# A change to a kernel

A Trainium2 kernel in raw Bass. Each change is traced through the code before it is run; then its result is given, and at the end why.

## The inputs

From the reference program:

~~~python
kernel_name = 'mk_gnn_preln_d2_gnn_r8_896af3'
_drawn_inputs = setup_inputs
def setup_inputs(seed: int=0):
    np.random.seed(seed)
    _w = jnp.asarray
    def _rec_inputs():
        import jax
        import jax.numpy as jnp
        _gk = jax.random.key(seed)
        x = -8.776e-05 + 1 * jax.random.normal(jax.random.fold_in(_gk, 1), (1250, 512), jnp.float32)
        _s = jax.random.randint(jax.random.fold_in(_gk, 2), (20000,), 0, 1250, jnp.int32)
        _d = jax.random.randint(jax.random.fold_in(_gk, 3), (20000,), 0, 1250, jnp.int32)
        _loop = jnp.arange(1250, dtype=jnp.int32)
        src = jnp.concatenate([_s, _d, _loop])
        dst = jnp.concatenate([_d, _s, _loop])
        _o = jnp.argsort(dst, stable=True)
        src = src[_o]
        dst = dst[_o]
        edge_weight = jax.random.uniform(jax.random.fold_in(_gk, 13), (41250,), jnp.float32, 0.0, 0.999998)
        return (x, src, dst, edge_weight)
    x, src, dst, edge_weight = _rec_inputs()
    def _L0_gnn_setup():
        import jax, jax.numpy as jnp
        import numpy as np
        N_NODES = 1250
        N_EDGES = 20000
        D_FEAT = 512
        OUT_CH = 512
        key = jax.random.key(seed)
        k1, k2, k3, k4 = jax.random.split(key, 4)
        x = jax.random.normal(k1, (N_NODES, D_FEAT), dtype=jnp.float32)
        edge_index = jax.random.randint(k2, (N_EDGES, 2), 0, N_NODES, dtype=jnp.int64)
        W = jax.random.normal(k3, (OUT_CH, 2 * D_FEAT), dtype=jnp.float32) / np.sqrt(2 * D_FEAT)
        b = jax.random.normal(k4, (OUT_CH,), dtype=jnp.float32) * 0.01
        return {'x': x, 'edge_index': edge_index, 'num_local_nodes': N_NODES, 'W': W, 'b': b}
    _L0_gnn_all = _L0_gnn_setup()
    _L0_gnn_in = {k: v for k, v in _L0_gnn_all.items() if k in ('W', 'b')}
    del _L0_gnn_all
    def _L1_gnn_setup():
        import jax, jax.numpy as jnp
        import numpy as np
        N_NODES = 12500
        N_EDGES = 50000
        IN_FT = 512
        OUT_FT = 512
        key = jax.random.key(seed)
        k_feat, k_ei, k_ew, k_w, k_a = jax.random.split(key, 5)
        feat = jax.random.normal(k_feat, (N_NODES, IN_FT), dtype=jnp.float32)
        edge_index = jax.random.randint(k_ei, (2, N_EDGES), 0, N_NODES, dtype=jnp.int64)
        edge_weight = jax.random.uniform(k_ew, (N_EDGES,), dtype=jnp.float32)
        bound = float(np.sqrt(6.0 / (IN_FT + OUT_FT)))
        W = jax.random.uniform(k_w, (OUT_FT, IN_FT), dtype=jnp.float32, minval=-bound, maxval=bound)
        alpha = jnp.array(0.25, dtype=jnp.float32)
        return {'feat': feat, 'edge_index': edge_index, 'edge_weight': edge_weight, 'num_nodes': N_NODES, 'W': W, 'alpha': alpha}
    _L1_gnn_all = _L1_gnn_setup()
    _L1_gnn_in = {k: v for k, v in _L1_gnn_all.items() if k in ('W', 'alpha')}
    del _L1_gnn_all
    return {'x': x, 'src': src, 'dst': dst, 'edge_weight': edge_weight, 'L0_gnn_W': _L0_gnn_in['W'], 'L0_gnn_b': _L0_gnn_in['b'], 'L1_gnn_W': _L1_gnn_in['W'], 'L1_gnn_alpha': _L1_gnn_in['alpha']}
def setup_inputs(seed=0):
    import zlib
    import numpy as np
    out = dict(_drawn_inputs(seed))
    spreads = {}
    factors = {'L0_gnn_b': 3.811}
    for name, (base, spread) in spreads.items():
        noise = np.random.default_rng([zlib.crc32(name.encode()), seed]).standard_normal(out[name].shape)
        drawn = base * np.exp(spread * noise) if base else spread * noise
        out[name] = jnp.asarray(drawn.astype(out[name].dtype))
    for name, factor in factors.items():
        out[name] = (out[name] * factor).astype(out[name].dtype)
    return out
~~~

## The kernel

This version passes the check below. Parts that the changes do not touch are left out, as marked.

~~~python
from contextlib import ExitStack
import concourse.bass as bass
from concourse import mybir
ALU = mybir.AluOpType
ACT = mybir.ActivationFunctionType
AX = mybir.AxisListType
F32 = mybir.dt.float32
F32R = mybir.dt.float32r
BF16 = mybir.dt.bfloat16
F16 = mybir.dt.float16
I32 = mybir.dt.int32
U16 = mybir.dt.uint16
P = 128
N = 1250
D = 512
E = 41250
BN = 125
NBLK = N // BN
NBKT = NBLK * NBLK
EROWS = 125
ECOLS = E // EROWS
TILE = 128
GRP = 4
SPREADS = 2
PAIR = 2
# ... lines 26 to 31 left out
NT = MIXC + PURE
AGRP = MGRP + NGRP
# ... lines 34 to 36 left out
TABLE_FIELDS = 2
# ... lines 38 to 42 left out
CHUNK = 66
NCHUNK = ECOLS // CHUNK
PICK = 7
NPICK = -(-NBKT // PICK)
HCOLS = 11
KINDS = ["AADADADADAVDADAADADADAADADADVADAD" * 2] * (NCHUNK - 1) + ["DAADVADADAV" * 6]
PE_COLS = [(k, c) for k in range(NCHUNK) for c in range(CHUNK) if KINDS[k][c] != "D"]
DMA_COLS = [(k, c) for k in range(NCHUNK) for c in range(CHUNK) if KINDS[k][c] == "D"]
FIRST = [sum(at < k for at, _ in PE_COLS) for k in range(NCHUNK + 1)]
ACT_BEFORE = [sum(KINDS[k][c] == "A" for k, c in PE_COLS[:q]) for q in range(len(PE_COLS))]
DVE_BEFORE = [sum(KINDS[k][c] == "V" for k, c in PE_COLS[:q]) for q in range(len(PE_COLS))]
BATCH = 14
BATCHES_OF = [range(k * BATCH, len(DMA_COLS), 2 * BATCH) for k in range(2)]
SENT = [sum(min(BATCH, len(DMA_COLS) - n) for n in BATCHES_OF[k]) for k in range(2)]
# ... lines 57 to 64 stand in the diff
HI_AT, LOW_AT, LO_AT = (19, 23), (23, 26), (27, 29)
UNROLL = 4
TURNS = (NGRP - 4) // UNROLL
REST = 2 + TURNS * UNROLL
KC = D // P
# ... lines 70 to 76 left out
def build(nc, x, src, dst, edge_weight, w0, b0, w1, alpha, out):
    rows_dram = nc.dram_tensor("edge_rows", [2, AGRP, GRP * P], BF16).ap()
    table_dram = nc.dram_tensor("edge_table", [1 + P * NT, TABLE_FIELDS], F32).ap()
    with ExitStack() as top:
        def sb(name, shape, dt, scope=top, side="left"):
            return scope.enter_context(nc.sbuf_tensor(name, shape, dt, side=side))
        def sem(name):
            return top.enter_context(nc.semaphore(name))
# ... lines 85 to 106 left out
        with ExitStack() as early:
            w_in = sb("w_in", [P, KC, 2 * D], F32, early, "right")
            zeros = sb("zeros", [P, NT, TABLE_FIELDS], F32, early, "right")
            def early_sb(name, shape, dt):
                return sb(name, shape, dt, early, "right")
            ones = early_sb("ones", [P, P], F32)
            before = early_sb("before", [P, P], F32)
# ... lines 114 to 118 left out
            zt = early_sb("zt", [EROWS, NBKT], F32)
            tiles_of = early_sb("tiles_of", [EROWS, NBKT], F32)
            tiles_to = early_sb("tiles_to", [EROWS, NBKT], F32)
            tile_base = early_sb("tile_base", [EROWS, NBKT], F32)
            slot_base = early_sb("slot_base", [EROWS, NBKT], F32)
            both = early_sb("both", [EROWS, NMIX], F32)
            own_mix = early_sb("own_mix", [NBKT, NBP * NBLK, 2], F32)
# ... lines 126 to 131 stand in the diff
            by_group = early_sb("by_group", [EROWS, ECOLS // HCOLS, NBLK, HCOLS], BF16)
        scope_ab = ExitStack()
        a_hi = sb("a_hi", [BN, NBLK * D], F32R, scope_ab, "right")
        a_lo = sb("a_lo", [BN, NBLK * D], F32R, scope_ab, "right")
        b_hi = sb("b_hi", [BN, NBLK * D], F32R, scope_ab, "right")
        b_lo = sb("b_lo", [BN, NBLK * D], F32R, scope_ab, "right")
        with ExitStack() as scope:
            def sb1(name, shape, dt, where=scope):
                return sb(name, shape, dt, where)
# ... lines 141 to 153 left out
            with ExitStack() as ranks:
                hot = sb1("hot", [EROWS + 3, NBKT, CHUNK], BF16, ranks)
            with ExitStack() as back:
# ... lines 157 to 159 left out
                started = sb1("started", [NBKT, PURE], F32, back)
                odd = sb1("odd", [P, MIXC], F32, back)
                spare_d = sb1("spare_d", [P, NT], F32, back)
            hot_room = sb1("hot_room", [P, NBKT * CHUNK], BF16)
# ... lines 164 to 178 stand in the diff
            lane = sb1("lane", [EROWS, 2, CHUNK], F32)
            row_no = sb1("row_no", [EROWS, ECOLS], I32)
            mix_no = sb1("mix_no", [EROWS, ECOLS], F32)
# ... lines 182 to 188 stand in the diff
            psum = scope.enter_context(nc.psum_tensor("psum1", [P, 8, 512], F32))
            code_ps = psum[:, 0, 0:NT]
            weight_ps = psum[:, 1, 0:NT]
            hist_ps = psum[0:HCOLS * NBLK, 0, 0:HCOLS * NBLK]
# ... lines 193 to 200 stand in the diff
            dst_in = sem("dst_in")
            weight_in = sem("weight_in")
            x_in = [sem(f"x_in{part}") for part in range(2)]
# ... lines 204 to 221 left out
            base_col = sem("base_col")
            base_out = sem("base_out")
            table_coef = sem("table_coef")
            started_ready = sem("started_ready")
            tables_ps = sem("tables_ps")
            counted = sem("counted")
            count_out = sem("count_out")
            scan_step = sem("scan_step")
            base_rows = sem("base_rows")
            counts_in = sem("counts_in")
            upper_row = sem("upper_row")
            mix_bases = sem("mix_bases")
            upper_in = sem("upper_in")
            slot_bases = sem("slot_bases")
            rows_in = sem("rows_in")
            hot_made = sem("hot_made")
            prefixed = sem("prefixed")
            planes_clear = sem("planes_clear")
            picked = sem("picked")
# ... lines 241 to 256 left out
            ones_row_r = sem("ones_row_r")
# ... lines 258 to 266 left out
            with nc.Block() as block:
                @block.sync
                def _(sp):
                    for rows in SPLIT:
                        sp.dma_start(src_i[rows], src.rearrange("(p c) -> p c", p=EROWS)[rows]).then_inc(src_in, 16)
                    def load_x(part):
                        for rows in SPLIT:
                            sp.dma_start(S[rows, X_PARTS[part]],
                                         x.rearrange("(b p) d -> p b d", p=BN)[rows, X_PARTS[part]]).then_inc(x_in[part], 16)
                    load_x(0)
                    sp.dma_start(bias_row[:], b0.rearrange("(a d) -> a d", a=1)).then_inc(small_in, 16)
# ... lines 278 to 297 stand in the diff
                    sp.dma_start(raw.rearrange("p t f -> p (t f)"),
                                 table_dram[1:1 + P * NT].rearrange("(p t) f -> p (t f)", p=P)).then_inc(table_in, 16)
                    sp.wait_ge(table_in, 16)
                    sp.wait_ge(small_in, 32)
                @block.gpsimd
                def _(pool):
                    steps = [0]
                    def own(ins):
                        steps[0] += 1
                        ins.then_inc(pool_own, 1)
                        pool.wait_ge(pool_own, steps[0])
# ... lines 309 to 311 left out
                    pool.affine_select(out=ident[:], in_=ones[:], compare_op=ALU.is_equal, fill=0.0, base=0,
                                       pattern=[[-1, P]], channel_multiplier=1).then_inc(consts, 1)
                    own(pool.affine_select(out=before[:], in_=ones[:], compare_op=ALU.is_gt, fill=0.0, base=0,
                                           pattern=[[1, P]], channel_multiplier=-1))
                    pool.affine_select(out=before[:], in_=before[:], compare_op=ALU.is_gt, fill=1.0, base=EROWS,
                                       pattern=[[0, P]], channel_multiplier=-1).then_inc(consts, 1)
                    pool.memset(zeros[:], 0.0).then_inc(cleared, 1)
# ... lines 319 to 331 stand in the diff
                    own(pool.tensor_scalar(t3, t2, -MAGIC, -float(NBLK), ALU.add, ALU.mult))
                    own(pool.tensor_tensor(t1, n_bkt, t3, ALU.add))
                    own(pool.tensor_scalar(t2, t1, -1.0, 1.0, ALU.mult, ALU.add))
                    own(pool.tensor_scalar(src_start, t2, 0.0, None, ALU.max))
                    pool.tensor_scalar(dst_coef, src_start, -float(NBLK), 1.0, ALU.mult, ALU.add).then_inc(table_coef, 1)
                    pool.wait_ge(pairs_ready, 1)
                    pair_of, part, upper_bits = blk_a[:, 1, :], local[:, 1, :], local[:, 0, :]
# ... lines 339 to 346 left out
                    pool.tensor_scalar(fields[:].bitcast(I32)[:, :, CODE_AT], upper_bits, 65536.0, None,
                                       ALU.mult).then_inc(code_ready, 1)
# ... lines 349 to 352 left out
                    pool.tensor_tensor(fields[:, :, CODE_AT + 2], weight[:], fields[:, :, CODE_AT + 1],
                                       ALU.subtract).then_inc(fields_ready, 1)
# ... lines 355 to 357 left out
                    for r in range(2):
                        pool.dma_start(bias_r[r:r + 1, :], bias_part[r][:]).then_inc(bias_in, 16)
# ... lines 360 to 375 left out
                def _(dve):
                    steps = [0]
                    def own(ins):
                        steps[0] += 1
                        ins.then_inc(vstep, 1)
                        dve.wait_ge(vstep, steps[0])
                    def hot_of_block(k, s):
                        cols = slice(k * CHUNK, (k + 1) * CHUNK)
# ... lines 384 to 402 stand in the diff
                        dve.wait_ge(prefixed, n + 1)
                        half = PICK * (g % 2) if k == 0 else 0
                        if g == 0:
                            dve.wait_ge(planes_clear, k + 1)
                        elif k == 0:
                            dve.wait_ge(picked, n - 1)
                        else:
                            dve.wait_ge(picked, n)
                        dve.copy_predicated(planes[:, half:half + nb, :].rearrange("p b c -> p (b c)"),
                                            hot[0:EROWS, g * PICK:g * PICK + nb, :].rearrange("p b c -> p (b c)").bitcast(U16),
                                            psum[0:EROWS, 3 + n % 3, 0:nb * CHUNK]).then_inc(picked, 1)
                    def slots(k):
                        cols = slice(k * CHUNK, (k + 1) * CHUNK)
                        quotient, upper, whole, after = (planes[:, i, :] for i in range(4))
                        tile, at = tile_no[:, k % 2, :], lane[:, k % 2, :]
                        dve.wait_ge(picked, (k + 1) * NPICK)
# ... lines 419 to 432 left out
                    def column(q):
# ... lines 434 to 442 left out
                        else:
                            shape = [EROWS, PIECES, TILE]
                            dve.scalar_tensor_tensor(out=lane_piece[r][:], in0=iota[0:EROWS, 0:TILE].unsqueeze(1).to_broadcast(shape),
                                                     scalar=lane[:, k % 2, at:at + 1],
                                                     in1=fields[:, c, PIECE_AT:PIECE_AT + PIECES].unsqueeze(2).to_broadcast(shape),
                                                     op0=ALU.is_equal, op1=ALU.mult).then_inc(dve_pieces, 1)
                    def moment(b, stage):
# ... lines 450 to 459 left out
                        if stage == 3:
                            dve.scalar_tensor_tensor(out=shift[0:BN, b:b + 1], in0=mv[:, b, 0:1], scalar=-1.0,
                                                     in1=rstd[0:BN, b:b + 1], op0=ALU.mult, op1=ALU.mult).then_inc(moments, 1)
                    def low_of_h(b):
                        dve.wait_ge(hT_hi, b + 1)
                        dve.tensor_tensor(h1T[1][:, :, 0:BN], turn_ps, h1T[0][:, :, 0:BN].bitcast(F32),
                                          ALU.subtract).then_inc(hT_lo, 1)
# ... lines 467 to 497 left out
                    dve.tensor_tensor(spread_sum[:], same_blk[:].unsqueeze(2).to_broadcast(shape),
                                      by_col[:].unsqueeze(1).to_broadcast(shape), ALU.mult).then_inc(spread_done, 1)
# ... lines 500 to 520 left out
                    own(dve.scalar_tensor_tensor(out=start, in0=pair_b, scalar=float(PAIR), in1=first_of_blk,
                                                 op0=ALU.mult, op1=ALU.subtract))
                    by_blk = tile_base.rearrange("p (s d) -> p s d", s=NBLK)
                    dve.tensor_tensor(by_blk, zt.rearrange("p (s d) -> p s d", s=NBLK),
                                      start.unsqueeze(2).to_broadcast([EROWS, NBLK, NBLK]), ALU.add).then_inc(base_ready, 1)
                    dve.wait_ge(base_ready, 1)
                    dve.tensor_scalar(slot_p[:, :, 0], base_p[:, :, 0], float(TILE), None, ALU.mult)
                    dve.scalar_tensor_tensor(out=slot_p[:, :, 1], in0=base_p[:, :, 0], scalar=float(TILE),
# ... lines 529 to 538 stand in the diff
                    for s in range(6, NBLK):
                        hot_of_block(0, s)
                        if s < 8:
                            moment(0, s - 6)
                    for g in range(NPICK):
# ... lines 544 to 547 left out
                    dve.wait_ge(base_col, 1)
                    dve.tensor_copy(col_base, base_col_ps).then_inc(base_out, 1)
# ... lines 550 to 552 left out
                    for k in range(NCHUNK):
                        for i in range(FIRST[k + 1] - FIRST[k]):
# ... lines 555 to 557 left out
                            if 0 < b < NBLK and stage in MOMENTS_AT:
                                moment(b, MOMENTS_AT.index(stage))
                            b, stage = divmod(q - REST_AT, STEP)
                            if stage == 0 and 0 <= b < NBLK:
                                low_of_h(b)
                            if k + 1 < NCHUNK:
                                if i < NBLK:
# ... lines 565 to 572 stand in the diff
                                if i == SLOTS_AT:
                                    slots(k + 1)
                                    dve.wait_ge(slots_ready, k + 2)
                            elif i == 0:
                                dve.wait_ge(base_out, 1)
                                dve.tensor_scalar(started[:], iota[0:NBKT, MIXC:NT], col_base, None, ALU.is_ge).then_inc(started_ready, 1)
# ... lines 579 to 588 left out
                    dve.tensor_scalar(local_s[:], upper, -float(SHIFT_S - 1), 0.0, ALU.add, ALU.max)
                    own(dve.scalar_tensor_tensor(out=local_d[:, 0:MIXC], in0=odd[:], scalar=1.0, in1=local_d[:, 0:MIXC],
                                                 op0=ALU.add, op1=ALU.mult))
# ... lines 592 to 613 stand in the diff
                                  hot[:, g * PICK:g * PICK + nb, :].rearrange("p b c -> p (b c)"),
                                  start=True, stop=True).then_inc(prefixed, 1)
                    def place(q):
# ... lines 617 to 622 left out
                        for f in range(PIECES):
                            mm = pe.matmul(code_ps if f == 0 else weight_ps, lane_piece[r][:, f, :], hot_tile[r][:],
                                           start=(q == 0 and f < 2), stop=True, skip_group_check=True)
                        mm.then_inc(placed, 1)
                    def turn_w(i):
                        if i >= 2:
                            pe.wait_ge(w_lo, i - 1)
                        for o in range(KC):
                            mm = pe.matmul(psum[:, 6 + i % 2, o * P:(o + 1) * P], w_in[:, o, i * P:(i + 1) * P], ident[:],
                                           start=(o == 0), stop=(o == KC - 1), skip_group_check=True)
                        mm.then_inc(w_ps, 1)
                    def low_w(i):
# ... lines 635 to 648 stand in the diff
                            pe.wait_ge(hT_lo, b)
                        for c in range(KC):
                            mm = pe.transpose(turn_ps[:, c, :], h1[:, c * P:(c + 1) * P], ident[0:BN, 0:BN])
                        mm.then_inc(h_ps, 1)
                    def product(b, m, c):
                        ps = psum[0:BN, AB_BANK[m], :]
                        if c == 0:
                            if b == 0 and m == 0:
                                pe.wait_ge(w_lo, 2 * KC)
                                pe.wait_ge(ones_row_r, 1)
# ... lines 659 to 666 left out
                        mm = pe.matmul(ps, h1T[1][:, c, 0:BN], w0T[0][:, m * KC + c, :], start=False, stop=(c == KC - 1))
                        if c == KC - 1:
                            mm.then_inc(ab_ps, 1)
                    def low(b, m):
                        pe.wait_ge(ab_hi_out, b * 2 + m + 1)
                        pe.matmul(psum[0:BN, AB_BANK[m], :], minus_ident[0:BN, 0:BN],
                                  (a_hi, b_hi)[m][:, b * D:(b + 1) * D], start=False, stop=True,
                                  skip_group_check=True).then_inc(ab_low, 1)
                    pe.wait_ge(digits_ready, 2 * NBLK)
                    pe.wait_ge(grouped, 1)
                    for g in range(ECOLS // HCOLS):
                        cols = slice(g * HCOLS, (g + 1) * HCOLS)
# ... lines 679 to 701 stand in the diff
                            q = FIRST[k] + i
                            place(q)
                            for b in range(NBLK):
                                stage = q - b * STEP
                                if stage == TURN_AT:
                                    turn_h(b)
                                if PRODUCT_AT <= stage < PRODUCT_AT + 2 * KC:
                                    product(b, (stage - PRODUCT_AT) // KC, (stage - PRODUCT_AT) % KC)
# ... lines 710 to 718 stand in the diff
                            elif i == 6:
                                pe.wait_ge(started_ready, 1)
                                pe.wait_ge(table_coef, 1)
                                pe.matmul(psum[0:1, 3, 0:PURE], dst_coef, started[:], start=True, stop=True)
                                pe.matmul(psum[0:1, 4, 0:PURE], all_one, started[:], start=True, stop=True)
                                pe.matmul(psum[0:1, 5, 0:PURE // PAIR], src_start, started[:, 0:PURE:PAIR],
                                          start=True, stop=True).then_inc(tables_ps, 1)
                @block.scalar
# ... lines 727 to 742 stand in the diff
                            return
                        r = q % RING
                        c = k * CHUNK + at
                        act.wait_ge(col_hot, ACT_BEFORE[q] + 1)
                        for f in range(PIECES):
                            ins = act.activation(lane_piece[r][:, f, :], hot_lane[r][:], ACT.Copy,
                                                 scale=fields[:, c, PIECE_AT + f:PIECE_AT + f + 1])
                        ins.then_inc(act_pieces, 1)
# ... lines 751 to 753 left out
                    def out_of_psum(b, m, part, done):
                        act.copy((a_hi, b_hi, a_lo, b_lo)[2 * part + m][:, b * D:(b + 1) * D],
                                 psum[0:BN, AB_BANK[m], :]).then_inc(done, 1)
# ... lines 757 to 764 left out
                    act.copy(before_b[:], before[:]).then_inc(act_own, 1)
                    act.mul(minus_ident[:], ident[:], -1.0).then_inc(act_own, 1)
                    for v in range(NBLK):
                        act.wait_ge(digits_ready, v + 1)
                        ins = act.copy(by_group[:, :, v, :], dig_s[:, v, :].rearrange("p (g c) -> p g c", c=HCOLS))
                    ins.then_inc(grouped, 1)
# ... lines 771 to 773 left out
                    def turned_weights(pair):
                        for i in (2 * pair, 2 * pair + 1):
                            act.wait_ge(w_ps, i + 1)
                            act.copy(w0T[0][:, i, :], psum[:, 6 + i % 2, :]).then_inc(w_hi, 1)
                        for i in (2 * pair, 2 * pair + 1):
# ... lines 779 to 801 stand in the diff
                                    deviation(b)
                                if stage == NORMAL_AT:
                                    act.wait_ge(moments, 4 * b + 4)
                                    normal(b)
                                if stage == ROUND_AT:
                                    act.wait_ge(h_ps, b + 1)
                                    act.copy(h1T[0][:, :, 0:BN], turn_ps).then_inc(hT_hi, 1)
# ... lines 809 to 826 left out
        M = sb("M", [BN, NBKT, BN], F32, scope_m)
# ... lines 828 to 843 left out
        edge_ps = [psum_scope.enter_context(nc.psum_tensor(f"edge_ps{k}", [P, D], F32)) for k in range(GRP)]
        node_ps = [psum_scope.enter_context(nc.psum_tensor(f"node_ps{k}", [BN, D], F32)) for k in range(2)]
        m_ps = [psum_scope.enter_context(nc.psum_tensor(f"m_ps{h}", [BN, PAIR, 2, OHW], F32)) for h in range(2)]
# ... lines 847 to 882 left out
        psum = tail.enter_context(nc.psum_tensor("psum3", [P, 8, 512], F32))
# ... lines 884 to 913 left out
        with nc.Block() as block:
            @block.sync
            def _(sp):
                for f, row in enumerate((row_d, row_s)):
                    sp.wait_ge(rows_out, f + 1)
                    sp.dma_start(rows_dram[f], row[:]).then_inc(rows_stored[f], 16)
                for g in range(1, AGRP):
                    for f in range(2):
                        k = (g - 1) % SPREADS * 2 + f
                        if g == 1:
                            sp.wait_ge(rows_stored[f], 16)
                        if g == 2 and f == 0:
                            sp.wait_ge(first_spread, 2)
                        if g > SPREADS:
                            had = g - SPREADS
                            sp.wait_ge(squared, squares_before(had) + (f + 1 if had < NGRP else 3 - f))
                        at = row_of(g)
                        sp.dma_start(spread[k][:], rows_dram[f, at:at + 1, :].to_broadcast([BN, GRP * P])).then_inc(spread_in[k], 16)
                sp.wait_ge(edge_ready, PURE + NMIX)
                sp.dma_start(w1_in[:], w1.rearrange("(o p) i -> p o i", p=P)).then_inc(w1_loaded, 16)
                for b in range(NBLK):
                    sp.wait_ge(out_ready, b + 1)
                    for rows in SPLIT:
                        sp.dma_start(out[b * BN:(b + 1) * BN, :][rows], result[b % 2][rows]).then_inc(stored[b % 2], 16)
                for k in range(2):
                    sp.wait_ge(stored[k], 32 * (NBLK // 2))
            @block.gpsimd
            def _(pool):
# ... lines 942 to 947 left out
                def weigh(g, k, h, first=False):
# ... lines 949 to 952 left out
                    for f, part in enumerate((weight_h[:].bitcast(F32), weight_l)):
                        pool.tensor_tensor(hot_w[h][:, :, f, :], hot_d[k][:, 0, h * PAIR:(h + 1) * PAIR, :],
                                           part[:, bass.ds(g * GRP + (MIXC + h * PAIR), PAIR)].unsqueeze(2)
                                           .to_broadcast([P, PAIR, OHW]), ALU.mult).then_inc(hots_w, 1)
                def add_weights(g, h, first=False):
                    at = offsets(g, h)
                    pool.wait_ge(m_joined, g * 2 + h + 1)
                    for j in range(PAIR):
# ... lines 961 to 964 left out
                        part = M.rearrange("p b n -> p (b n)")[:, bass.ds(at[j], BN)]
                        pool.tensor_tensor(part, part, pair_w[h][:, j, 0, 0:BN], ALU.add).then_inc(m_added, 1)
# ... lines 967 to 979 left out
                def weigh_mixed(m):
# ... lines 981 to 988 left out
                    for f, part in enumerate((weight_h[:].bitcast(F32), weight_l)):
                        pool.tensor_tensor(hot_w[h][:, f], hot_d[(NGRP + u) % 2][:, :, j, :],
                                           part[:, m:m + 1].unsqueeze(2).to_broadcast([P, 2, OHW]), ALU.mult).then_inc(mix_weighed, 1)
# ... lines 992 to 997 left out
            def _(pe):
# ... lines 999 to 1004 left out
                def weights(g, k, h, first=False):
                    pe.wait_ge(hots_w, g * 4 + 2 * h + 2)
                    if not first:
                        pe.wait_ge(m_copied, g * 2 + h - 1)
                    for j in range(PAIR):
                        mm = pe.matmul(m_ps[h][:, j], hot_s[k][:, h * PAIR + j, 0:BN], hot_w[h][:, j], start=True, stop=True)
                    mm.then_inc(m_ready, 1)
# ... lines 1012 to 1047 left out
                for f, local in enumerate((local_d, local_s)):
                    for j in range(GRP):
                        mm = pe.transpose(edge_ps[f][0:AGRP, j * P:(j + 1) * P], local[:, j:NT:GRP], ident[:])
                    mm.then_inc(rows_ps, 1)
# ... lines 1052 to 1070 left out
                def edges_mixed(m):
# ... lines 1072 to 1077 left out
                    first, second, source = (slice(b * D, (b + 1) * D) for b in (2 * p, 2 * p + 1, s))
# ... lines 1079 to 1096 left out
                def weights_mixed(m):
# ... lines 1098 to 1104 left out
                    for f in range(2):
                        mm = pe.matmul(m_ps[h][:, 0], hot_s[k][:, j, 0:BN], hot_w[h][:, f], start=f == 0, stop=f == 1)
                    mm.then_inc(mix_ps, 1)
# ... lines 1108 to 1123 left out
                def turn_h(b):
# ... lines 1125 to 1127 left out
                    for c in range(KC):
                        mm = pe.transpose(psum[:, 4 + b % 2, c * BN:(c + 1) * BN], h2[b % 2][:, c * P:(c + 1) * P],
                                          ident[0:BN, 0:BN])
                    mm.then_inc(h2_ps, 1)
                def turn_w1(i):
                    for o in range(KC):
                        mm = pe.transpose(psum[:, i, o * P:(o + 1) * P], w1_in[:, o, i * P:(i + 1) * P], ident[:])
                    mm.then_inc(w1_ps, 1)
# ... lines 1136 to 1145 left out
                for b in range(NBLK):
# ... lines 1147 to 1153 left out
                    for c in range(KC):
                        if b == 0:
                            pe.wait_ge(w1_lo, c + 1)
                        mm = product(psum[0:BN, 6 + b % 2, :], [part[:, c, 0:BN] for part in h2T[b % 2]],
                                     [part[:, c, :] for part in w1T], c == 0, c == KC - 1)
                    mm.then_inc(g_ps, 1)
                for d in range(NBLK):
# ... lines 1161 to 1163 left out
                    for s in range(NBLK):
                        if d == 0:
                            pe.wait_ge(g_lo, s + 1)
                        mm = product(psum[0:BN, d % 8, :], [part[:, s, 0:BN] for part in M_d[d % 2]],
                                     [part[:, s, :] for part in G], s == 0, s == NBLK - 1)
                    mm.then_inc(out_ps, 1)
            @block.scalar
            def _(act):
# ... lines 1172 to 1177 left out
                def one_hot_of(n, hot):
                    act.wait_ge(squared, n)
                    act.activation(hot[:], square[:], ACT.Relu, bias=1.0, scale=-1.0).then_inc(turned, 1)
                def copy_weights(g, h, first=False):
# ... lines 1182 to 1184 left out
                    act.copy(pair_w[h][:], m_ps[h][:]).then_inc(m_copied, 1)
# ... lines 1186 to 1204 left out
                def next_mixed(v, j):
                    g = NGRP + v
                    n, pair, turn = squares_before(g), (g - 1) % SPREADS * 2, (g - 1) // SPREADS
# ... lines 1208 to 1496 left out
~~~

## The check

Each version is built for the chip and then run in the instruction-level simulator with its race detector on. The run must end, and the outputs must be finite and agree with the reference within bounds. A version can fail by a data race, a semaphore race, a deadlock, NaN or inf, wrong values, a read of memory that it has not written, or a refusal by the build. The simulator fills memory that was never written with NaN and refuses most reads of bytes that still belong to an earlier tile. The race detector takes semaphore waits and drains, with what follows from them, as order. Queue order serves between TensorE's matmuls and transposes, except in the row-tile case below; on another engine it does not order a compute instruction's write after an earlier compute instruction's read, whatever the distance. It also counts as data races, when nothing orders them, two engines on one PSUM bank and 32-partition quadrant, reads included; two matmuls from different row tiles of one tiling mode into one bank and quadrant; and two Pool instructions in which different Q7 cores both read or both write the same 16 partitions, the cores being counted from each operand's start partition. A wait on an engine's compute instruction covers its earlier compute instructions. Most reads of SBUF or PSUM bytes last written under another tensor's name are refused, padding included.

## Change 1, to the kernel above

~~~diff
--- before.py
+++ after.py
@@ -57,8 +57,6 @@
 SPLIT = (slice(0, 112), slice(112, BN))
 X_PARTS = (slice(0, 2), slice(2, NBLK))
 BASES_AT, PREFIX_AT, PICK_AT, SLOTS_AT = 4, 9, 14, 30
-WEIGHTS_AMONG = [1, 2, 4, 5, 7, 8, 10, 11]
-COUNT_BACK, COPY_BACK = 7, 3
 STEP = 16
 MOMENTS_AT, STD_AT = (2, 3, 11, 12), 4
 NORMAL_AT, TURN_AT, ROUND_AT, REST_AT, PRODUCT_AT = 2, 5, 8, 12, 13
@@ -126,6 +124,9 @@
             base_up = early_sb("base_up", [NBKT, CHUNK], BF16)
             blk_small = early_sb("blk_small", [EROWS, 6, NBLK], F32)
             ones_row = early_sb("ones_row", [EROWS, NBKT], F32)
+            first_two = early_sb("first_two", [P, P], F32)
+            keep = early_sb("keep", [NBKT, ECOLS], BF16)
+            counts_out = early_sb("counts_out", [NBLK, NCHUNK, NBLK, CHUNK], BF16)
             own_base = early_sb("own_base", [NBKT, NBKT], F32)
             bias_row = early_sb("bias_row", [1, D], F32)
             bias_part = [sb(f"bias_{part}", [1, D], F32R, early, "right") for part in ("hi", "lo")]
@@ -164,15 +165,13 @@
             weight_all = raw[:, :, W_AT]
             iota = sb1("iota", [P, NT + 1], F32)
             minus_ident = sb1("minus_ident", [P, P], F32R)
-            ones_r = sb1("ones_r", [2, P], F32R)
+            ones_r = sb1("ones_r", [P, P], F32R)
             before_b = sb1("before_b", [P, P], BF16)
-            keep = sb1("keep", [NBKT, CHUNK + 1], BF16)
-            counts_out = sb1("counts_out", [NBLK, NBLK, CHUNK], BF16)
-            counts = sb1("counts", [NBKT, CHUNK + 2], BF16)
-            running = [sb1(f"running{k}", [NBKT, CHUNK + 1], F32) for k in range(2)]
-            base_hi = sb1("base_hi", [NBKT, CHUNK], BF16)
-            base_lo = sb1("base_lo", [NBKT, CHUNK], BF16)
-            bases_at = sb1("bases_at", [NBKT, 2], F32)
+            counts = sb1("counts", [NBKT, ECOLS], BF16)
+            running = sb1("running", [NBKT, ECOLS + 1], F32)
+            base_hi = sb1("base_hi", [NBKT, ECOLS], BF16)
+            base_lo = sb1("base_lo", [NBKT, ECOLS], BF16)
+            mix_at = sb1("mix_at", [NBKT, 1], F32)
             planes = sb1("planes", [EROWS, 2 * PICK, CHUNK], F32)
             slot = sb1("slot", [EROWS, CHUNK], F32)
             tile_no = sb1("tile_no", [EROWS, 2, CHUNK], F32)
@@ -182,7 +181,7 @@
             in_mix = sb1("in_mix", [EROWS, CHUNK], BF16)
             bkt_small = sb1("bkt_small", [NBKT, 8], F32)
             w0T = [sb1(f"w0T_{part}", [P, 2 * KC, D], F32R) for part in ("hi", "lo")]
-            bias_r = sb1("bias_r", [2, D], F32R)
+            bias_r = sb1("bias_r", [P, D], F32R)
             n_bkt, t1, t2, t3, src_start, col_base, dst_coef, all_one = (bkt_small[:, i:i + 1] for i in range(8))
             h1 = sb1("h1", [BN, D], F32)
             h1T = [sb1(f"h1T_{part}", [P, KC, BN + 1], F32R) for part in ("hi", "lo")]
@@ -193,8 +192,9 @@
             total_ps = psum[0:EROWS, 1, 0:NBKT]
             base_col_ps = psum[0:NBKT, 1, 128:129]
             HALF = CHUNK // 2
+            COUNT_BANKS = ((4, 5), (0, 2), (6, 7), (4, 5), (0, 2))
             def count_ps(k):
-                return [psum[0:NBLK, bank, 0:HALF * NBLK] for bank in ((0, 2) if k == 1 else (4, 5))]
+                return [psum[0:NBLK, bank, 0:HALF * NBLK] for bank in COUNT_BANKS[k]]
             turn_ps = psum[:, 2, 0:KC * BN].rearrange("p (c n) -> p c n", c=KC)
             AB_BANK = (7, 6)
             src_in = sem("src_in")
@@ -278,20 +278,23 @@
                     sp.dma_start(alpha_t[:], alpha.rearrange("(a d) -> a d", a=1).to_broadcast([P, 1])).then_inc(small_in, 16)
                     def counts_by_bucket(k):
                         sp.wait_ge(count_out, k + 1)
-                        if k > 0:
-                            sp.wait_ge(scan_step, k)
-                        sp.dma_start(counts[:, 2:CHUNK + 2], counts_out[:]).then_inc(counts_in, 16)
+                        sp.dma_start(counts[:, k * CHUNK:(k + 1) * CHUNK], counts_out[:, k]).then_inc(counts_in, 16)
+                    def rows_of_bases(k):
+                        for r, part in enumerate((base_hi, base_lo)):
+                            sp.wait_ge(base_rows, 2 * min(k, 1) + r + 1)
+                            if k > 0 and r == 0:
+                                sp.wait_ge(picked, k * NPICK)
+                            sp.dma_start(hot[EROWS + r:EROWS + r + 1], part[:, k * CHUNK:(k + 1) * CHUNK]).then_inc(rows_in, 16)
                     counts_by_bucket(0)
-                    for k in range(NCHUNK):
-                        for r, part in enumerate((base_hi, base_lo)):
-                            sp.wait_ge(base_rows, 2 * k + r + 1)
-                            sp.dma_start(hot[EROWS + r:EROWS + r + 1], part[:]).then_inc(rows_in, 16)
-                        if k == 0:
-                            sp.wait_ge(upper_row, 1)
-                            sp.dma_start(hot[EROWS + 2:EROWS + 3], base_up[:]).then_inc(upper_in, 16)
-                            load_x(1)
-                        if k + 1 < NCHUNK:
-                            counts_by_bucket(k + 1)
+                    counts_by_bucket(1)
+                    rows_of_bases(0)
+                    sp.wait_ge(upper_row, 1)
+                    sp.dma_start(hot[EROWS + 2:EROWS + 3], base_up[:]).then_inc(upper_in, 16)
+                    for k in range(2, NCHUNK):
+                        counts_by_bucket(k)
+                    load_x(1)
+                    for k in range(1, NCHUNK):
+                        rows_of_bases(k)
                     for k in range(2):
                         sp.wait_ge(scattered[k], 16 * SENT[k])
                     sp.wait_ge(slots_ready, NCHUNK)
@@ -319,13 +322,16 @@
                     pool.wait_ge(cleared, 1)
                     pool.dma_start(table_dram[1:1 + P * NT].rearrange("(p t) f -> p (t f)", p=P),
                                    zeros.rearrange("p t f -> p (t f)")).then_inc(cleared_dram, 16)
-                    pool.memset(counts[:, 0:2], 0.0)
                     pool.memset(keep[:], 1.0).then_inc(consts, 1)
                     own(pool.iota(n_bkt, [[0, 1]], base=0, channel_multiplier=1,
                                   allow_small_or_imprecise_dtypes=True))
                     pool.iota(minus_no[:], [[0, 1]], base=-1, channel_multiplier=-1,
                               allow_small_or_imprecise_dtypes=True).then_inc(consts, 1)
-                    pool.tensor_copy(ones_r[:], ones[0:2, :]).then_inc(ones_row_r, 1)
+                    own(pool.memset(first_two[:], 1.0))
+                    own(pool.affine_select(out=first_two[:], in_=first_two[:], compare_op=ALU.is_gt, fill=0.0, base=2,
+                                           pattern=[[0, P]], channel_multiplier=-1))
+                    pool.tensor_copy(ones_r[:], first_two[:]).then_inc(ones_row_r, 1)
+                    own(pool.tensor_copy(bias_r[:], zeros.rearrange("p t f -> p (t f)")[:, 0:D]))
                     own(pool.memset(all_one, 1.0))
                     own(pool.tensor_scalar(t1, n_bkt, -(NBLK - 1) / 2, 1.0 / NBLK, ALU.add, ALU.mult))
                     own(pool.tensor_scalar(t2, t1, MAGIC, None, ALU.add))
@@ -384,19 +390,17 @@
                         dve.tensor_tensor(hot[0:EROWS, s * NBLK:(s + 1) * NBLK, :], dig_d[:, :, cols],
                                           dig_s[:, s, cols].unsqueeze(1).to_broadcast([EROWS, NBLK, CHUNK]),
                                           ALU.mult).then_inc(hot_made, 1)
-                    def bases(k):
-                        dve.wait_ge(counts_in, 16 * (k + 1))
-                        start = bases_at[:, 0:1] if k == 0 else running[(k - 1) % 2][:, CHUNK:CHUNK + 1]
-                        if k > 0:
-                            dve.wait_ge(scan_step, k)
-                        dve.tensor_tensor_scan(running[k % 2][:], keep[:], counts[:, 1:CHUNK + 2], start, ALU.mult,
-                                               ALU.add).then_inc(scan_step, 1)
-                        if k > 0:
-                            dve.wait_ge(rows_in, 32 * k)
-                        dve.wait_ge(scan_step, k + 1)
-                        dve.tensor_copy(base_hi[:], running[k % 2][:, 0:CHUNK]).then_inc(base_rows, 1)
-                        dve.wait_ge(base_rows, 2 * k + 1)
-                        dve.tensor_tensor(base_lo[:], running[k % 2][:, 0:CHUNK], base_hi[:], ALU.subtract).then_inc(base_rows, 1)
+                    def bases(part):
+                        first, last = (0, CHUNK) if part == 0 else (CHUNK, ECOLS)
+                        cols = slice(first, last)
+                        dve.wait_ge(counts_in, 16 if part == 0 else 16 * NCHUNK)
+                        dve.tensor_tensor_scan(running[:, first + 1:last + 1], keep[:, cols], counts[:, cols],
+                                               running[:, first:first + 1], ALU.mult, ALU.add).then_inc(scan_step, 1)
+                        dve.wait_ge(scan_step, part + 1)
+                        dve.tensor_copy(base_hi[:, cols], running[:, cols]).then_inc(base_rows, 1)
+                        dve.wait_ge(base_rows, 2 * part + 1)
+                        dve.tensor_tensor(base_lo[:, cols], running[:, cols], base_hi[:, cols],
+                                          ALU.subtract).then_inc(base_rows, 1)
                     def pick(k, g):
                         n = k * NPICK + g
                         nb = min(PICK, NBKT - g * PICK)
@@ -529,10 +533,10 @@
                                              in1=total_p[:, :, 0], op0=ALU.mult, op1=ALU.add).then_inc(slot_bases, 1)
                     dve.wait_ge(slot_bases, 1)
                     dve.scalar_tensor_tensor(out=own_base[:], in0=slot_base[0:NBKT, :], scalar=1.0, in1=ident[0:NBKT, 0:NBKT],
-                                             op0=ALU.mult, op1=ALU.mult, accum_out=bases_at[:, 0:1]).then_inc(mix_bases, 1)
+                                             op0=ALU.mult, op1=ALU.mult, accum_out=running[:, 0:1]).then_inc(mix_bases, 1)
                     dve.scalar_tensor_tensor(out=own_mix[:], in0=base_p[0:NBKT, :, 1:2].to_broadcast([NBKT, NMIX, 2]), scalar=1.0,
                                              in1=ident[0:NBKT, 0:NBKT].rearrange("p (q k) -> p q k", k=2),
-                                             op0=ALU.mult, op1=ALU.mult, accum_out=bases_at[:, 1:2]).then_inc(mix_bases, 1)
+                                             op0=ALU.mult, op1=ALU.mult, accum_out=mix_at[:]).then_inc(mix_bases, 1)
                     dve.wait_ge(consts, 5)
                     dve.wait_ge(mix_bases, 1)
                     bases(0)
@@ -565,8 +569,8 @@
                                     hot_of_block(k + 1, i)
                                 if i == NBLK:
                                     dve.memset(planes[:, 0:PICK, :], 0.0).then_inc(planes_clear, 1)
-                                if i == BASES_AT:
-                                    bases(k + 1)
+                                if k == 0 and i == BASES_AT:
+                                    bases(1)
                                 for g in range(NPICK):
                                     if i == PICK_AT + g:
                                         pick(k + 1, g)
@@ -592,22 +596,23 @@
                     dve.tensor_scalar(local_o[:], local_d[:, 0:MIXC], -1.0, None, ALU.mult)
                 @block.tensor
                 def _(pe):
-                    def count(k, cols):
-                        for c in cols:
-                            if c == 0 and k > 1:
-                                pe.wait_ge(picked, k * NPICK)
+                    def count(k):
+                        if k > 2:
+                            pe.wait_ge(count_out, k - 2)
+                        for c in range(CHUNK):
                             at = k * CHUNK + c
                             mm = pe.matmul(count_ps(k)[c // HALF][:, (c % HALF) * NBLK:(c % HALF + 1) * NBLK],
                                            dig_s[:, :, at], dig_d[:, :, at], start=True, stop=True)
-                        if CHUNK - 1 in cols:
-                            mm.then_inc(counted, 1)
+                        mm.then_inc(counted, 1)
                     def prefix(k, g):
                         n = k * NPICK + g
                         nb = min(PICK, NBKT - g * PICK)
+                        pe.wait_ge(hot_made, k * NBLK + -(-(g * PICK + nb) // NBLK))
                         if g == 0:
-                            pe.wait_ge(hot_made, (k + 1) * NBLK)
                             pe.wait_ge(rows_in, 32 * (k + 1))
                             pe.wait_ge(upper_in, 16)
+                            if k == 0:
+                                pe.wait_ge(count_out, 4)
                         if n >= 3:
                             pe.wait_ge(picked, n - 2)
                         pe.matmul(psum[0:EROWS, 3 + n % 3, 0:nb * CHUNK], before_b[0:EROWS + 3, 0:EROWS],
@@ -635,14 +640,9 @@
                         pe.wait_ge(w_hi, i + 1)
                         pe.matmul(psum[:, 6 + i % 2, :], minus_ident[:], w0T[0][:, i, :], start=False, stop=True,
                                   skip_group_check=True).then_inc(w_low, 1)
-                    def weights(pair):
-                        for i in (2 * pair, 2 * pair + 1):
-                            turn_w(i)
-                        for i in (2 * pair, 2 * pair + 1):
-                            low_w(i)
                     def weights_part(n):
                         pair, part = divmod(n, 4)
-                        (turn_w, turn_w, low_w, low_w)[part](2 * (pair + 2) + part % 2)
+                        (turn_w, turn_w, low_w, low_w)[part](2 * pair + part % 2)
                     def turn_h(b):
                         pe.wait_ge(h_ready, b + 1)
                         if b >= 1:
@@ -679,23 +679,23 @@
                         mm = pe.matmul(hist_ps, by_group[:, g].rearrange("p s c -> p (s c)"), dig_d[:, :, cols],
                                        start=(g == 0), stop=(g == ECOLS // HCOLS - 1))
                     mm.then_inc(hist_done, 1)
-                    count(0, range(CHUNK))
+                    count(0)
                     pe.wait_ge(spread_done, 1)
                     pe.matmul(total_ps, ones[0:HCOLS * NBLK, 0:EROWS], spread_sum.rearrange("p s d -> p (s d)"),
                               start=True, stop=True).then_inc(totals, 1)
-                    count(1, range(CHUNK))
+                    for k in range(1, NCHUNK):
+                        count(k)
+                    pe.wait_ge(slot_bases, 1)
+                    pe.matmul(base_col_ps, tile_base[0:1, :], ones[0:1, 0:1], start=True, stop=True).then_inc(base_col, 1)
                     pe.wait_ge(w_loaded, 16)
                     pe.wait_ge(act_own, 2)
-                    weights(0)
-                    pe.wait_ge(slot_bases, 1)
-                    pe.matmul(base_col_ps, tile_base[0:1, :], ones[0:1, 0:1], start=True, stop=True).then_inc(base_col, 1)
-                    weights(1)
+                    pe.wait_ge(count_out, 3)
                     for g in range(NPICK):
                         prefix(0, g)
-                        if g in WEIGHTS_AMONG:
-                            weights_part(WEIGHTS_AMONG.index(g))
+                        weights_part(g)
+                    weights_part(NPICK)
                     pe.wait_ge(base_out, 1)
-                    pe.wait_ge(count_out, 2)
+                    pe.wait_ge(count_out, NCHUNK)
                     for k in range(NCHUNK):
                         last = FIRST[k + 1] - FIRST[k] - 1
                         for i in range(last + 1):
@@ -710,9 +710,6 @@
                                 for m in range(2):
                                     if stage == LOW_AT[m]:
                                         low(b, m)
-                            part = i - last + COUNT_BACK
-                            if k + 2 < NCHUNK and 0 <= part < 3:
-                                count(k + 2, range(CHUNK // 3 * part, CHUNK // 3 * (part + 1)))
                             if k + 1 < NCHUNK:
                                 if PREFIX_AT <= i < PREFIX_AT + NPICK:
                                     prefix(k + 1, i - PREFIX_AT)
@@ -727,16 +724,10 @@
                 def _(act):
                     def copy_counts(k):
                         act.wait_ge(counted, k + 1)
-                        if k > 0:
-                            act.wait_ge(counts_in, 16 * k)
-                        if k == 1:
-                            for h in range(2):
-                                ins = act.copy(counts_out[:, :, h * HALF:(h + 1) * HALF],
-                                               count_ps(k)[h].rearrange("s (c d) -> s d c", d=NBLK))
-                            ins.then_inc(count_out, 1)
-                            return
-                        act.copy(counts_out.rearrange("s d (h c) -> s d h c", h=2),
-                                 psum[0:NBLK, 4:6, 0:HALF * NBLK].rearrange("s h (c d) -> s d h c", d=NBLK)).then_inc(count_out, 1)
+                        for h in range(2):
+                            ins = act.copy(counts_out[:, k, :, h * HALF:(h + 1) * HALF],
+                                           count_ps(k)[h].rearrange("s (c d) -> s d c", d=NBLK))
+                        ins.then_inc(count_out, 1)
                     def pieces(q):
                         k, at = PE_COLS[q]
                         if KINDS[k][at] != "A":
@@ -779,23 +770,21 @@
                             act.wait_ge(w_low, i + 1)
                             act.copy(w0T[1][:, i, :], psum[:, 6 + i % 2, :]).then_inc(w_lo, 1)
                     act.wait_ge(act_own, 2)
-                    copy_counts(0)
-                    turned_weights(0)
+                    for k in range(3):
+                        copy_counts(k)
                     act.wait_ge(mix_bases, 2)
-                    act.activation(base_up[:], bases_at[:, 1:2].to_broadcast([NBKT, CHUNK]), ACT.Copy,
+                    act.activation(base_up[:], mix_at[:].to_broadcast([NBKT, CHUNK]), ACT.Copy,
                                    bias=-float(MID_TILE) * UPPER, scale=UPPER).then_inc(upper_row, 1)
-                    turned_weights(1)
-                    copy_counts(1)
+                    for k in range(3, NCHUNK):
+                        copy_counts(k)
                     deviation(0)
-                    turned_weights(2)
-                    turned_weights(3)
+                    for pair in range(KC):
+                        turned_weights(pair)
                     act.wait_ge(cleared_dram, 16)
                     for k in range(NCHUNK):
                         for i in range(FIRST[k + 1] - FIRST[k]):
                             q = FIRST[k] + i
                             pieces(q)
-                            if k + 2 < NCHUNK and i == FIRST[k + 1] - FIRST[k] - 1 - COPY_BACK:
-                                copy_counts(k + 2)
                             for b in range(NBLK):
                                 stage = q - b * STEP
                                 if stage + STEP == STD_AT and b > 0:
~~~

### Trace

1. The hunks in the diff's order.
   - Constants: `WEIGHTS_AMONG`, `COUNT_BACK` and `COPY_BACK` go.
   - Early scope: gains `first_two`, `keep [100, 330]` and `counts_out [10, 5, 10, 66]`.
   - Left scope: `ones_r` and `bias_r` grow to 128 partitions. `counts`, `base_hi` and `base_lo` become 330 wide, `running` becomes one 331-wide tensor, and `mix_at` is new.
   - PSUM: `COUNT_BANKS` = (4,5), (0,2), (6,7), (4,5), (0,2).
   - SP: the count DMAs are issued earlier, `rows_of_bases` is new, and the `scan_step` wait goes.
   - Pool: `first_two` is built, `bias_r` is zeroed, and the memset of `counts` goes.
   - DVE: `bases(part)` runs twice. `accum_out` goes to `running[:, 0:1]` and `mix_at`.
   - PE: `count(k)` is whole and early, `prefix` waits change, and the weights move among the prefixes.
   - ACT: `copy_counts` is uniform and early.

2. Scan arithmetic. ECOLS = 41250 / 125 = 330, CHUNK = 66, NCHUNK = 5. `bases(0)` starts from `running[:, 0]`, the bucket's slot base, and writes `running[:, 1:67]`. Columns 0 to 65 are then exclusive prefixes. `bases(1)` starts from `running[:, 66]` and writes 67 to 330, which fits the width of 331. Formerly a zero in `counts[:, 1]` gave the same shift, so dropping `pool.memset(counts[:, 0:2], 0.0)` loses nothing. Is the first start ready? `dve.wait_ge(mix_bases, 1)` precedes `bases(0)`, and `scan_step` 1 is waited for before `bases(1)`. Values and same-engine order hold.

3. PSUM banks. `count(1)` writes banks 0 and 2 after `pe.wait_ge(spread_done, 1)`, so the DVE read of `hist_ps` in bank 0 is past. `count(2)` uses 6 and 7, with no printed earlier user. `count(3)` returns to 4 and 5 after `count_out` 1, and `count(4)` to 0 and 2 after `count_out` 2. Weight turns write 6 and 7 after `count_out` 3. Prefixes use banks 3, 4 and 5, and `prefix(0, 0)` waits for `count_out` 4. `place` in banks 0 and 1 comes after `count_out` 5 and `base_out` 1. No bank meets a second engine.

4. Can the engines wait in a circle? ACT copies counts 0 to 2, then waits for `mix_bases` 2 from DVE. DVE needs the totals, which PE issues between `count(0)` and `count(1)`. `count(3)` and `count(4)` need only copies 0 and 1. SP sends counts 0 and 1, then waits for `base_rows` 1, which needs `counts_in` 16. `prefix(0, 0)` needs `count_out` 4, which ACT reaches after `base_up`. `weights_part` covers 0 to 15: 15 among the prefixes and one after, eight turns and eight lows in four pairs, matching `turned_weights(pair)` over KC = 4. No circle shows in the printed lines.

5. Early memory is reused by `a_hi` and its fellows on the right. `counts_out` is last read by the count DMAs and `keep` by `bases(1)` at k = 0, i = 4. `bases(1)` waits for `counts_in` 80, so all five DMAs have ended. Does ACT's first store into `a_hi`, around stage 19, follow? PE's products depend on DVE's `low_of_h(0)` at q = 12, through `hT_lo`; it comes later on DVE than `bases(1)`. The product's own first waits are partly left out, but it reads `h1T[1]`, which that step writes. This suspicion does not reach a failure on the printed lines.

6. `hot` rows. `rows_of_bases(k)` for k > 0 waits for `picked` = 15k before overwriting rows 125 and 126, so prefixes of chunk k-1 are done. `rows_in` is waited for at 32(k+1), the full sum of both DMAs sent so far. The pair for chunk k+1 is held until `picked` = 15(k+1), which follows that wait. Its increments cannot stand in. `hot_made` for g = 0, k = 0 is ceil(7/10) = 1 and for g = 14 is 10, covering every block read.

7. The same question for `counts_in`: can increments other than those meant meet a wait? The first waiter is `dve.wait_ge(counts_in, 16 if part == 0 else 16 * NCHUNK)`, meaning DMA 0. SP now issues `counts_by_bucket(0)` and at once `counts_by_bucket(1)`, both with `.then_inc(counts_in, 16)`. Between them stands only `sp.wait_ge(count_out, k + 1)`, here 2.

8. Is `count_out` 2 ordered after the DVE wait, or after DMA 0's end? It comes from ACT's `copy_counts(1)`, which waits for `counted` 2. PE's `count(1)` waits for `spread_done`, which DVE signals well before `bases(0)`. The old `act.wait_ge(counts_in, 16 * k)` in `copy_counts` is removed, and so is SP's `sp.wait_ge(scan_step, k)`. Nothing makes DMA 1 wait for DMA 0 or for `bases(0)`. DMA 2 is held by `rows_of_bases(0)`, which needs `base_rows`, so only DMA 1 competes.

9. What follows. With both DMAs in flight, `counts_in` can reach 16 from a mixture, or from DMA 1 alone. The Trainium skill on DMA states that completion is not FIFO per issuing engine, and that two DMAs in flight sharing one semaphore can satisfy a wait before the first has landed. `bases(0)` would then scan `counts[:, 0:66]` not yet landed. The wait at 80 is the total of all five and is sound. The passing code's gate on `scan_step` k kept exactly one count DMA open per wait; it is gone.

10. Remaining places. `zeros` is read for `bias_r` after `cleared` 1, and its first 512 values need NT of at least 256, which 41250 / 128 edges exceeds. `bias_r` is zeroed under `own` before the bias DMAs write rows 0 and 1. `first_two` keeps partitions where 2 - p > 0, that is two rows. `mix_at` is read by ACT after `mix_bases` 2. Space on the left changes little; the early total cannot be formed.

11. Weighing: arithmetic, banks and waits close. The fault is the shared `counts_in` at threshold 16, which two unordered DMA increments can meet; that lack of order is present on every schedule. The detector should name it as a semaphore race, ahead of any data race on `counts` that it implies.

Verdict before the run: it fails with a semaphore race (chance of passing: 8 in 100).

### Result

The version failed with a semaphore race.

~~~text
SemaphoreRace: DVE (I-698) waits for semaphore $132 counts_in >= 16, which can be met by SP (I-59) (incremented it to 16) and also by SP (I-61) (incremented it to 32): on hardware the wait may pass after either.
~~~

## Trying a fix

Steps 7 to 9 found this: DVE I-698 is the `counts_in` wait for 16 in `bases(0)`, SP I-59 is count DMA 0, and I-61 is DMA 1. The repair tried here orders DMA 1 after DMA 0's full increment while keeping both transfers early.

~~~diff
--- before.py
+++ after.py
@@ -287,4 +287,5 @@
                             sp.dma_start(hot[EROWS + r:EROWS + r + 1], part[:, k * CHUNK:(k + 1) * CHUNK]).then_inc(rows_in, 16)
                     counts_by_bucket(0)
+                    sp.wait_ge(counts_in, 16)
                     counts_by_bucket(1)
                     rows_of_bases(0)
~~~

SP issues DMA 1 only after DMA 0 has brought `counts_in` to 16, so DMA 1's increments follow those that `bases(0)` counts. DMAs 2 to 4 stay behind `base_rows`, and 80 remains the total. The added wait needs only `copy_counts(0)`, so it closes no circle and costs no space. `rows_in` is gated by `picked` already. The remaining risk is a fault hidden behind this one, perhaps in early memory reuse or a left-out line. Chance of passing: 84 in 100.

The patched version passed the check.

The run confirms that ordering count DMA 1 after DMA 0's full increment removes the race, and it brought out no second fault; the patched version was not run on a chip. The patch cures the fault. It gives up only the overlap of DMA 0 with DMA 1, while the early issue of both before `rows_of_bases(0)` stays.

## Why change 1 failed

The deciding rule is on the Trainium skill's DMA page: two DMAs in flight on one semaphore can satisfy a wait before the first has landed. An increment that a wait did not count is safe when it is ordered after the wait, or after the increments that the wait counted; DMA 1's was ordered after neither. Before the change, `copy_counts(1)` waited for `counts_in`, and SP waited for `scan_step` and, ahead of `counts_by_bucket(k + 1)`, for `base_rows`. That page reports stale data from such sharing on trn2, so a chip can be harmed.

The trace in hindsight. The forecast before the run was right, for the right cause. Steps 7 to 9 decided it and hold.

Step 8's "only DMA 1 competes" holds, since DMA 2 follows `rows_of_bases(0)`, which needs `base_rows`. That is why one wait ahead of `counts_by_bucket(1)` was enough.

Step 9's "The wait at 80 is the total of all five" recounts as 5 × 16 = 80, and the patched version keeps it.

Steps 4 and 5 leaned on left-out lines, and step 10 left the early space total open. The patched version adds one SP wait and leaves the rest of those parts unaltered. Its pass settles the doubts about a circle of waits, early memory and space for the simulator and the build.

To carry over. When a change issues several DMAs early on one semaphore, check for each wait below the final total what orders the next DMA's increment after that wait or after the increments it counts; list the waits that the removed lines took with them.
